# A change to a kernel

A Trainium2 kernel in Tile. Each change is traced through the code before it is run; then its result is given, and at the end why.

## The inputs

From the reference program:

~~~python
kernel_name = 'mk_seq_preln_d1_jaxref_r4_9ed6d1'
_drawn_inputs = setup_inputs
def setup_inputs(seed: int=0):
    np.random.seed(seed)
    _w = jnp.asarray
    def _L0_attn_setup():
        import jax, jax.numpy as jnp
        import numpy as np
        DIM = 256
        HEADS = 16
        DIM_HEAD = 64
        DIM_INNER = HEADS * DIM_HEAD
        def rms_norm(x, gamma):
            eps = 1e-12
            norm = jnp.maximum(jnp.linalg.norm(x, axis=-1, keepdims=True), eps)
            return x / norm * x.shape[-1] ** 0.5 * (gamma + 1.0)
        key = jax.random.key(seed)
        k1, k2, k3 = jax.random.split(key, 3)
        x = jax.random.normal(k1, (2, 512, DIM), dtype=jnp.float32)
        gamma = jnp.zeros((DIM,), dtype=jnp.float32)
        w_qkv = jax.random.normal(k2, (DIM, DIM_INNER * 3), dtype=jnp.float32) * DIM ** (-0.5)
        w_out = jax.random.normal(k3, (DIM_INNER, DIM), dtype=jnp.float32) * DIM_INNER ** (-0.5)
        return {'x': x, 'gamma': gamma, 'w_qkv': w_qkv, 'w_out': w_out}
    _L0_attn_in = _L0_attn_setup()
    def _L0_ffn_setup():
        import jax, jax.numpy as jnp
        import numpy as np
        NUM_EXPERTS = 8
        TOP_K = 2
        key = jax.random.key(seed)
        ks = jax.random.split(key, 4)
        B, S, H, F = (4, 1024, 256, 1024)
        x = jax.random.normal(ks[0], (B, S, H), dtype=jnp.float32)
        router_w = jax.random.normal(ks[1], (H, NUM_EXPERTS), dtype=jnp.float32) * 0.02
        w1 = jax.random.normal(ks[2], (H, F), dtype=jnp.float32) * 0.02
        b1 = jnp.zeros((F,), dtype=jnp.float32)
        w2 = jax.random.normal(ks[3], (F, H), dtype=jnp.float32) * 0.02
        b2 = jnp.zeros((H,), dtype=jnp.float32)
        return {'x': x, 'router_w': router_w, 'w1': w1, 'b1': b1, 'w2': w2, 'b2': b2}
    _L0_ffn_in = _L0_ffn_setup()
    _d = {'L0_attn_x': _L0_attn_in['x'], 'L0_attn_gamma': _L0_attn_in['gamma'], 'L0_attn_w_qkv': _L0_attn_in['w_qkv'], 'L0_attn_w_out': _L0_attn_in['w_out'], 'L0_ffn_router_w': _L0_ffn_in['router_w'], 'L0_ffn_w1': _L0_ffn_in['w1'], 'L0_ffn_b1': _L0_ffn_in['b1'], 'L0_ffn_w2': _L0_ffn_in['w2'], 'L0_ffn_b2': _L0_ffn_in['b2']}
    _x0 = _d['L0_attn_x']
    _d['L0_attn_x'] = jax.random.normal(jax.random.fold_in(jax.random.key(seed), 1), (8, 512, 256), dtype=_x0.dtype)
    del _x0
    return _d
def setup_inputs(seed=0):
    import zlib
    import numpy as np
    out = dict(_drawn_inputs(seed))
    spreads = {'L0_attn_gamma': (0.0, 0.416), 'L0_ffn_b1': (0.0, 0.1), 'L0_ffn_b2': (0.0, 0.1)}
    factors = {'L0_ffn_router_w': 8.0}
    for name, (base, spread) in spreads.items():
        noise = np.random.default_rng([zlib.crc32(name.encode()), seed]).standard_normal(out[name].shape)
        drawn = base * np.exp(spread * noise) if base else spread * noise
        out[name] = jnp.asarray(drawn.astype(out[name].dtype))
    for name, factor in factors.items():
        out[name] = (out[name] * factor).astype(out[name].dtype)
    return out
~~~

## The kernel

This version passes the check below. Parts that the changes do not touch are left out, as marked.

~~~python
from contextlib import ExitStack
from math import log
import concourse.bass as bass
import concourse.tile as tile
from concourse import mybir
from concourse.bass import ts
from concourse.masks import make_identity
from concourse._compat import with_exitstack
F32 = mybir.dt.float32
F32R = mybir.dt.float32r
F16 = mybir.dt.float16
U32 = mybir.dt.uint32
AF = mybir.ActivationFunctionType
ALU = mybir.AluOpType
AX = mybir.AxisListType
PSUM = bass.MemoryType.PSUM
DRAM = bass.MemoryType.DRAM
HEADS = 16
DH = 64
LN_EPS = 1e-5
NORM_EPS = 1e-12
P = 128
KEEP = False
PIN = 127
FREE = 1
RING = 4
SHIFT = 10
VW = 130
class Ordered:
    def __init__(self, tc, engine, on=False):
        self.tc, self.engine, self.on, self.last = tc, engine, on, None
    def __getattr__(self, name):
        method = getattr(self.engine, name)
        def issue(*args, **kw):
            i = method(*args, **kw)
            if self.on:
                if self.last is not None:
                    self.tc.add_manual_dep(
                        i.ins, self.last.name,
                        mybir.DependencyInfo(
                            mybir.DependencyClass.NoSync, mybir.DependencyReason.DATA
# ... lines 42 to 48 left out
    def __init__(self, tc):
        nc = tc.nc
        self.tensor = Ordered(tc, nc.tensor, True)
        self.vector, self.scalar = Ordered(tc, nc.vector), Ordered(tc, nc.scalar)
        self.gpsimd, self.sync = Ordered(tc, nc.gpsimd), Ordered(tc, nc.sync)
    def keep_order(self, on):
        for e in (self.vector, self.scalar, self.gpsimd, self.sync):
            e.on = on
# ... lines 57 to 70 left out
):
    nc = Core(tc)
    nc.keep_order(True)
    B, S, D = x.shape
    INNER = HEADS * DH
    NE = router_w.shape[1]
    NF = w1.shape[1] // P
    NT = S // P
    NC = D // P
    NP = HEADS // 2
    NTA = B * NT
    const = ctx.enter_context(tc.tile_pool(name="const", bufs=1))
    stat = ctx.enter_context(tc.tile_pool(name="stat", bufs=1))
    tiny = ctx.enter_context(tc.tile_pool(name="tiny", bufs=3))
    stage = ctx.enter_context(tc.tile_pool(name="stage", bufs=6))
    dram = ctx.enter_context(tc.tile_pool(name="dram", bufs=1, space=DRAM))
# ... lines 87 to 89 left out
    def load_x(b, queues=(nc.sync,)):
        xs[b] = const.tile([P, NT, D], F32, tag="x", name=f"x{b}", bufs=2)
        for i, q in enumerate(queues):
            rows = ts(i, NT // len(queues))
            q.dma_start(out=xs[b][:, rows, :], in_=xr[b][:, rows, :])
    def staged(name, src, eng, shape=(NC, 512)):
        t = stage.tile([P, *shape], F32, tag="stage", name=name)
        eng.dma_start(out=t, in_=src)
        return t
    wqkv_r = w_qkv.rearrange("(c p) f -> p c f", p=P)
    load_x(0, (nc.sync, nc.scalar))
    gam = const.tile([P, NC], F32, name="gam")
    nc.sync.dma_start(out=gam, in_=gamma.rearrange("(c p) -> p c", p=P))
    raw = {}
    for name, off, eng in (
        ("q0", 0, nc.scalar), ("k0", INNER, nc.sync), ("v0", 2 * INNER, nc.sync),
        ("v1", 2 * INNER + 512, nc.sync), ("q1", 512, nc.sync), ("k1", INNER + 512, nc.sync),
    ):
        raw[name] = staged(f"w_{name}", wqkv_r[:, :, off : off + 512], eng)
    load_x(1)
    w_r = const.tile([P, NC, NE], F32, name="w_r")
    nc.sync.dma_start(out=w_r, in_=router_w.rearrange("(c p) e -> p c e", p=P))
    b_1 = const.tile([P, NF], F32, name="b_1")
    nc.sync.dma_start(out=b_1, in_=b1.rearrange("(c p) -> p c", p=P))
    b_2 = const.tile([P, D], F32, name="b_2")
    nc.sync.dma_start(out=b_2, in_=b2.partition_broadcast(P))
    ident = const.tile([P, P], F32, name="ident")
    make_identity(tc.nc, ident)
    halves = const.tile([P, 2, NT], F32, name="halves")
    nc.vector.memset(halves[:, 0, :], -0.5)
    nc.vector.memset(halves[:, 1, :], 0.5)
    ones = const.tile([P, P], F32R, name="ones")
    nc.vector.memset(ones.bitcast(F32), 1.0)
    gam1 = const.tile([P, NC], F32, name="gam1")
    first = const.tile([P, 1], F32, name="first")
    nc.scalar.activation(first, ones[:, 0:1].bitcast(F32), AF.Exp)
    wqk = [const.tile([P, NC, HEADS, P], F32R, tag=f"big{i}", name=f"wqk{i}") for i in range(2)]
    wr = const.tile([P, NC, 2 * NE], F32R, name="wr")
    def split(hi, lo, src, eng):
        nc.scalar.copy(hi, src)
        eng.tensor_tensor(lo, src, hi.bitcast(F32), ALU.subtract)
    def part_qk(n, half, c):
        hs, cs = slice(half * 8, half * 8 + 8), ts("qk".index(n), DH)
        src = raw[f"{n}{half}"].rearrange("p c (h e) -> p c h e", e=DH)[:, c]
        return wqk[0][:, c, hs, cs], wqk[1][:, c, hs, cs], src
    x2d = [dram.tile([P, NT, D], F32, tag=f"x2_{b}", name=f"x2_{b}") for b in range(B)]
    yTd = [dram.tile([P, NC, 2, S], F32, tag=f"yT_{b}", name=f"yT_{b}") for b in range(B)]
    comb = stat.tile([P, B, NT], F32, name="comb")
    with ExitStack() as att:
        work = att.enter_context(tc.tile_pool(name="work", bufs=1))
        e_p = att.enter_context(tc.tile_pool(name="e", bufs=4))
        hl_p = att.enter_context(tc.tile_pool(name="hl", bufs=2))
        o_p = att.enter_context(tc.tile_pool(name="o", bufs=2))
        ps_a = att.enter_context(tc.tile_pool(name="ps_a", bufs=2, space=PSUM))
        ps_s = att.enter_context(tc.tile_pool(name="ps_s", bufs=2, space=PSUM))
        ps_o = att.enter_context(tc.tile_pool(name="ps_o", bufs=1, space=PSUM))
        ps_m = att.enter_context(tc.tile_pool(name="ps_m", bufs=3, space=PSUM))
        def ring(name):
            return [work.tile([P, S], F32R, tag=f"{name}{r}", name=f"{name}{r}") for r in range(RING)]
        KK, QQ, K1, QL = ring("KK"), ring("QQ"), ring("K1"), ring("QL")
        VT = [work.tile([P, HEADS, VW], F16, tag=f"VT{r}", name=f"VT{r}") for r in range(2 * NT)]
        wv = [work.tile([P, NC, INNER], F32R, tag=f"wv{i}", name=f"wv{i}") for i in range(2)]
        wo = [work.tile([P, NP, D], F32R, tag=f"wo{i}", name=f"wo{i}") for i in range(2)]
        MX = [work.tile([P, 32], F32, tag=f"MX{r}", name=f"MX{r}") for r in range(3)]
        xnT, O, OT, po, hl = {}, {}, {}, {}, {}
        def bank(name):
            return ps_m.tile([P, S], F32, tag="pm", name=name)
        scales, wsq = {}, {}
        def square_wv(c, j):
            if j not in wsq:
                wsq[j] = stage.tile([P, NC, 512], F32R, tag="stage", name=f"wsq{j}")
            nc.scalar.activation(
                wsq[j][:, c, :], raw[f"v{j}"][:, c, :], AF.Square, scale=gam1[:, c : c + 1]
            )
        def sum_wv():
            pn = bank("pn")
            for j in range(NP):
                for c in range(NC):
                    nc.tensor.matmul(
                        pn[:, 2 * j : 2 * j + 2], wsq[j // 4][:, c, ts(j % 4, P)], ones[:, 0:2],
                        start=(c == 0 and j == 0), stop=(c == NC - 1), skip_group_check=True,
                    )
            return pn[:, 0 : 2 * NP].rearrange("p (j two) -> p j two", two=2)[:, :, 0]
        def find_scales(pn):
            v = nc.vector
            n2 = stat.tile([P, NP], F32, name="n2")
            v.tensor_scalar(n2, pn, 1e-30, 1e36, ALU.max, ALU.min)
            u = stat.tile([P, NP], U32, name="u")
            v.tensor_scalar(u, n2.bitcast(U32), 23, None, ALU.logical_shift_right)
            v.tensor_scalar(u, u, 3, None, ALU.add)
            v.tensor_scalar(u, u, 1, None, ALU.logical_shift_right)
            s = stat.tile([P, NP], U32, name="s")
            v.tensor_scalar(s, u, -1, 202, ALU.mult, ALU.add)
            si = stat.tile([P, NP], U32, name="si")
            v.tensor_scalar(si, u, 52, None, ALU.add)
            v.tensor_scalar(s, s, 23, None, ALU.logical_shift_left)
            v.tensor_scalar(si, si, 23, None, ALU.logical_shift_left)
            scales["v"], scales["o"] = s.bitcast(F32), si.bitcast(F32)
        def spread_scales(j, eng):
            dg = stage.tile([P, 4, P], F32R, tag="stage", name=f"dg{j}")
            ps = bank(f"ps{j}")
            for i in range(4):
                k = 4 * j + i
                eng.tensor_scalar(dg[:, i, :], ident, scales["v"][:, k : k + 1], None, ALU.mult)
            for i in range(4):
                nc.tensor.matmul(ps[:, ts(i, P)], ones, dg[:, i, :], start=True, stop=True)
            return ps
        def scale_wv(c, j, ps):
            rv = raw[f"v{j}"][:, c, :]
            nc.vector.tensor_tensor(rv, rv, ps, ALU.mult)
        def split_wv(c, j, eng):
            cols = ts(j, 512)
            split(wv[0][:, c, cols], wv[1][:, c, cols], raw[f"v{j}"][:, c, :], eng)
        raw_o = {}
        def load_wo(j):
            wo_r = w_out.rearrange("(c p) d -> p c d", p=P)
            raw_o[j] = staged(f"w_o{j}", wo_r[:, ts(j, 4), :], nc.sync, (4, D))
        def split_wo(k):
            t = raw_o[k // 4][:, k % 4, :]
            nc.vector.tensor_scalar(t, t, scales["o"][:, k : k + 1], None, ALU.mult)
            split(wo[0][:, k, :], wo[1][:, k, :], t, nc.vector)
        def split_wr():
            hi, lo = wr[:, :, 0:NE], wr[:, :, NE : 2 * NE]
            split(hi, lo, w_r, nc.vector)
        norm1, norm2 = {}, {}
        def new_norm(norm, b, tag):
            norm[b] = [tiny.tile([P, NT], F32, tag=f"{n}{tag}", name=n) for n in ("nm", "ssq")]
        def square(nm, ssq, xt, t):
            sq = e_p.tile([P, D], F32, tag="e", name="sq")
            c = slice(t, t + 1)
            nc.scalar.activation(sq, xt[:, t, :], AF.Square, bias=nm[:, c], accum_out=ssq[:, c])
        def sums1(b, ts_):
            if b not in norm1:
                new_norm(norm1, b, 1)
            nm = norm1[b][0][:, ts_]
            nc.vector.tensor_reduce(nm, xs[b][:, ts_, :], AX.X, ALU.add)
            nc.vector.tensor_scalar_mul(nm, nm, -1.0 / D)
        def scale1(b):
            ssq = norm1[b][1]
            t = tiny.tile([P, 2, NT], F32, tag="pow1", name="pow1")
            nc.vector.tensor_scalar(t[:, 0, :], ssq, 1.0 / D, LN_EPS, ALU.mult, ALU.add)
            nc.vector.tensor_scalar_max(t[:, 1, :], ssq, 1e-30)
            nc.gpsimd.tensor_tensor(t, t, halves, ALU.pow)
            norm1[b] += [t[:, 1, :], t[:, 0, :]]
        def scale1_length(b):
            norm, rstd = norm1[b][2:]
            nc.vector.tensor_mul(norm, norm, rstd)
        def scale1_floor(b):
            nc.vector.tensor_scalar_max(norm1[b][2], norm1[b][2], NORM_EPS)
        def scale1_invert(b):
            nc.vector.reciprocal(norm1[b][2], norm1[b][2])
        def scale1_product(b):
            norm, rstd = norm1[b][2:]
            nc.vector.scalar_tensor_tensor(norm, rstd, float(D) ** 0.5, norm, ALU.mult, ALU.mult)
        SCALE1 = (scale1, scale1_length, scale1_floor, scale1_invert, scale1_product)
        xn = {}
        def normalize(norm, b, t, tag):
            if t == 0:
                xn[tag, b] = work.tile([P, NT, D], F32, tag="xn", name=f"{tag}{b}")
            nm, _, sc = norm[b][:3]
            c = slice(t, t + 1)
            nc.vector.tensor_scalar(
                xn[tag, b][:, t, :], xs[b][:, t, :], nm[:, c], sc[:, c], ALU.add, ALU.mult
            )
        def transpose_x(b, c):
            if c == 0:
                xnT[b] = work.tile([P, NC, 2, S], F32R, tag="xnT", name=f"xnT{b}")
            pt = bank("pt")
            for t in range(NT):
                nc.tensor.transpose(pt[:, ts(t, P)], xn["x", b][:, t, ts(c, P)], ident)
            g = gam1[:, c : c + 1]
            hi, lo = xnT[b][:, c, 0, :], xnT[b][:, c, 1, :]
            return (
                lambda: nc.scalar.activation(hi, pt, AF.Copy, scale=g),
                lambda: nc.vector.scalar_tensor_tensor(
                    lo, pt, g, hi.bitcast(F32), ALU.mult, ALU.subtract
                ),
            )
        PARTS = ((0, 0), (1, 0), (0, 1))
        def make_v(b, t, j):
            pm = bank("pv")
            k = 0
            for c in range(NC):
                for i, m in PARTS:
                    nc.tensor.matmul(
                        pm, xnT[b][:, c, i, ts(t, P)], wv[m][:, c, ts(j, 512)],
                        start=(k == 0), stop=(k == 3 * NC - 1),
                    )
                    k += 1
            vt = VT[(b % 2) * NT + t][:, 8 * j : 8 * j + 8, :]
            src = pm.rearrange("p (h e) -> p h e", e=DH)
            return (
                lambda: nc.scalar.copy(vt[:, :, 0:DH], src),
                lambda: nc.vector.tensor_tensor(
                    vt[:, :, DH + 2 : VW], src, vt[:, :, 0:DH], ALU.subtract
                ),
            )
        def qkv(g):
            b, h = divmod(g, HEADS)
            pm = bank("pqk")
            k = 0
            for c in range(NC):
                for i, m in PARTS:
                    nc.tensor.matmul(
                        pm, wqk[m][:, c, h, :], xnT[b][:, c, i, :],
                        start=(k == 0), stop=(k == 3 * NC - 1),
                    )
                    k += 1
            r = g % RING
            kk, qq, k1, ql = KK[r], QQ[r], K1[r], QL[r]
            def copy(dst, src):
                nc.sync.dma_start(out=dst.bitcast(F32), in_=src.bitcast(F32))
            def high():
                nc.scalar.copy(kk, pm)
                copy(qq[0:DH, :], kk[0:DH, :])
                copy(k1[0:DH, :], kk[DH:P, :])
                copy(qq[DH:P, :], kk[0:DH, :])
            def low():
                nc.vector.tensor_tensor(ql, pm, kk.bitcast(F32), ALU.subtract)
                copy(kk[0:DH, :], ql[DH:P, :])
            return high, low
        def find_max(g, t):
            r = g % RING
            pa = ps_a.tile([P, S], F32, tag="pa", name="pa")
            nc.tensor.matmul(pa, QQ[r][0:DH, ts(t, P)], K1[r][0:DH, :], start=True, stop=True)
            mx = MX[g % len(MX)]
            return lambda: nc.vector.tensor_reduce(
                mx[:, t : t + 1], pa, AX.X, ALU.max, negate=True
            )
        def place_max(g):
            mt = tiny.tile([32, P], F32, tag="mt", name=f"mt{g}")
            for i in range(4):
                nc.vector.transpose(mt[:, ts(i, 32)], MX[g % len(MX)][ts(i, 32), :])
            nc.vector.tensor_scalar_add(mt[0:NT, :], mt[0:NT, :], SHIFT * log(2.0) * DH**0.5)
            dst = QL[g % RING][DH : DH + 1, :].bitcast(F32)
            nc.sync.dma_start(out=dst.rearrange("o (t q) -> o t q", t=NT), in_=mt[0:NT, :])
        def scores(g, c):
            r = g % RING
            ps = ps_s.tile([P, S], F32, tag="ps", name="ps")
# ... lines 329 to 332 left out
            if c == 0:
                hl[g] = [
                    hl_p.tile([P, NT, S], F16, tag=f"e{i}", name=f"e{i}_{g}") for i in range(2)
                ]
            hi, lo = hl[g][0][:, c, :], hl[g][1][:, c, :]
            e = e_p.tile([P, S], F32, tag="e", name="e")
            def exp():
                nc.scalar.activation(e, ps, AF.Exp, scale=DH**-0.5)
                nc.scalar.activation(hi, ps, AF.Exp, scale=DH**-0.5)
            return exp, lambda eng: eng.tensor_tensor(lo, e, hi, ALU.subtract)
        def weigh(g, c):
            b, h = divmod(g, HEADS)
            if c == 0:
                po[g] = ps_o.tile([P, NT, P], F32, tag="po", name=f"po{g}")
# ... lines 347 to 357 left out
        def divide(g):
            h = g % HEADS
            hl.pop(g)
            rden = tiny.tile([P, NT, 1], F32, tag="rden", name="rden")
            nc.vector.reciprocal(rden, po[g][:, :, DH : DH + 1])
            if h % 2 == 0:
                O[g // 2] = o_p.tile([P, NT, P], F32, tag="O", name=f"O{g // 2}")
            nc.vector.tensor_tensor(
                O[g // 2][:, :, ts(h % 2, DH)], po.pop(g)[:, :, 0:DH],
                rden.to_broadcast([P, NT, DH]), ALU.mult,
            )
        def transpose_o(p):
            pt = bank("pot")
            for t in range(NT):
                nc.tensor.transpose(pt[:, ts(t, P)], O[p][:, t, :], ident)
            O.pop(p)
            OT[p] = stage.tile([P, 2, S], F32R, tag="stage", name=f"OT{p}")
            hi, lo = OT[p][:, 0, :], OT[p][:, 1, :]
            return (
                lambda: nc.scalar.copy(hi, pt),
                lambda: nc.vector.tensor_tensor(lo, pt, hi.bitcast(F32), ALU.subtract),
            )
        def project(b, half, t):
            pm = bank("pp")
            k = 0
# ... lines 383 to 396 left out
            def add():
                nc.vector.scalar_tensor_tensor(
                    xt, pm[:, :D], 1.0, xt, ALU.mult, ALU.add, accum_out=nm
                )
                nc.sync.dma_start(out=x2d[b][:, t, :], in_=xt)
                nc.vector.tensor_scalar_mul(nm, nm, -1.0 / D)
            return None, add
        def square1(b, t):
            square(*norm1[b][:2], xs[b], t)
        def square2(b, t):
            square(*norm2[b][:2], xs[b], t)
        def scale2(b):
            t = tiny.tile([P, NT], F32, tag="pow2", name="pow2")
            nc.vector.tensor_scalar(t, norm2[b][1], 1.0 / D, LN_EPS, ALU.mult, ALU.add)
            nc.gpsimd.tensor_tensor(t, t, halves[:, 0, :], ALU.pow)
            norm2[b].append(t)
        yTs, lgT = {}, {}
        def transpose_y(b, c):
# ... lines 415 to 417 left out
            yT = stage.tile([P, 2, S], F32R, tag="stage", name=f"yT{b}_{c}")
            yTs[b, c] = yT
            hi, lo = yT[:, 0, :], yT[:, 1, :]
            def high():
                nc.scalar.copy(hi, py)
                nc.sync.dma_start(out=yTd[b][:, c, 0], in_=hi.bitcast(F32))
            def low():
                nc.vector.tensor_tensor(lo, py, hi.bitcast(F32), ALU.subtract)
                nc.sync.dma_start(out=yTd[b][:, c, 1], in_=lo.bitcast(F32))
            return high, low
        def router_logits(b):
# ... lines 429 to 439 left out
            lgT[b] = e_p.tile([2 * NE, S], F32, tag="e", name="lgT")
            return lambda: nc.scalar.copy(lgT[b], pl[0 : 2 * NE, :]), None
        def transpose_logits(b):
            pr = bank("pr")
            for t in range(NT):
                nc.tensor.transpose(
                    pr[:, ts(t, 2 * NE)], lgT[b][:, ts(t, P)], ident[0 : 2 * NE, 0 : 2 * NE]
                )
            lg = tiny.tile([P, NT, 2 * NE], F32, tag="lg", name="lg")
            lgs[b] = lg
            return None, lambda: nc.vector.tensor_copy(lg, pr[:, 0 : NT * 2 * NE])
        lgs = {}
        def route(b):
            prob = tiny.tile([P, NT, NE], F32, tag="prob", name="prob")
            one = tiny.tile([P, NT, 1], F32, tag="one", name="one")
            best = tiny.tile([P, NT, 8], F32, tag="best", name="best")
            tops, v = best[:, :, 0:2], nc.vector
            ones8 = one.to_broadcast([P, NT, NE])
            def best_of(t):
                v.max(best[:, t, :], prob[:, t, :])
            return [
                lambda: v.tensor_tensor(
                    prob, lgs[b][:, :, 0:NE], lgs[b][:, :, NE : 2 * NE], ALU.add
                ),
                lambda: v.tensor_reduce(one, prob, AX.X, ALU.max),
                lambda: v.tensor_tensor(prob, prob, ones8, ALU.subtract),
                lambda: nc.scalar.activation(prob, prob, AF.Exp),
                lambda: v.tensor_reduce(one, prob, AX.X, ALU.add),
                lambda: v.reciprocal(one, one),
                lambda: v.tensor_tensor(prob, prob, ones8, ALU.mult),
                lambda: [best_of(t) for t in range(NT)],
                lambda: v.tensor_reduce(one, tops, AX.X, ALU.add),
                lambda: v.reciprocal(one, one),
                lambda: v.tensor_tensor(tops, tops, one.to_broadcast([P, NT, 2]), ALU.mult),
                lambda: v.tensor_reduce(comb[:, b, :], tops, AX.X, ALU.add),
            ]
        def both(fn, *args):
            for part in fn(*args):
                if part is not None:
                    part()
        for r in range(len(MX)):
            nc.gpsimd.memset(MX[r], 0.0)
        for r in range(RING):
            nc.gpsimd.memset(K1[r][DH : DH + 1, :].bitcast(F32), 1.0)
        for r in range(2 * NT):
            nc.gpsimd.memset(VT[r][:, :, DH : DH + 2], 1.0)
        for t in range(NT):
            sums1(0, slice(t, t + 1))
            square(*norm1[0], xs[0], t)
        nc.vector.tensor_scalar_add(gam1, gam, 1.0)
        scale1(0)
        for c in range(NC):
            split(*part_qk("q", 0, c), nc.vector)
        for c in range(NC):
            split(*part_qk("k", 0, c), nc.gpsimd)
        for fn in SCALE1[1:]:
            fn(0)
        for t in range(NT):
            normalize(norm1, 0, t, "x")
        for c in range(NC):
            square_wv(c, 0)
        for c in range(NC):
            both(transpose_x, 0, c)
        for c in range(NC):
            square_wv(c, 1)
        both(qkv, 0)
        pn = sum_wv()
        both(qkv, 1)
        find_scales(pn)
        for j in range(2):
            ps = spread_scales(j, nc.vector)
            for c in range(NC):
                scale_wv(c, j, ps)
            for c in range(NC):
                split_wv(c, j, (nc.vector, nc.gpsimd)[c])
        units = {}
        def at(slot, pos, fn, *args):
            units.setdefault((slot, pos), []).append((fn, args))
        bits = ([], [])
        def bit(row, slot, fn, *args):
            bits[row].append((slot, fn, args))
        def take(s, n=1):
            for row in bits:
                for _ in range(n):
                    if row and row[0][0] <= s:
                        _, fn, args = row.pop(0)
                        fn(*args)
        routes = {}
        def route_step(b, k):
            if k == 0:
                routes[b] = route(b)
            routes[b][k]()
        NH = B * HEADS
        for b in range(B):
            s0 = b * HEADS
            for p in range(NP - (b == B - 1)):
                at(s0 + 2 * p + 3, "a", transpose_o, b * NP + p)
            when = ((10, "a"), (10, "b"), (11, "b"), (12, "a"))
            if b == B - 1:
                when = ((12, "b"), (13, "b"), (14, "a"), (14, "b"))
            for t, (slot, pos) in enumerate(when):
                at(s0 + slot, pos, project, b, 0, t)
            for i in range(2 * NT):
                if b == 0:
                    at(-2 + i // 4, "b", make_v, b, i // 2, i % 2)
                else:
                    at(s0 - 3 + (i + 1) // 2, "ba"[i % 2], make_v, b, i // 2, i % 2)
            if b + 1 < B:
                for t, (slot, pos) in enumerate(((18, "a"), (18, "b"), (19, "b"), (20, "a"))):
                    at(s0 + slot, pos, project, b, 1, t)
                    bit(1, s0 + slot + (0.5 if pos == "a" else 1), square2, b, t)
                bit(1, s0 + 20.5, scale2, b)
                for t in range(NT):
                    bit(1, s0 + 20.5, normalize, norm2, b, t, "y")
                if b + 2 < B:
                    bit(1, s0 + 21, load_x, b + 2)
                for c in range(NC):
                    at(s0 + 23 + c, "ba"[c], transpose_y, b, c)
                at(s0 + 24, "b", router_logits, b)
                at(s0 + 26, "a", transpose_logits, b)
                for k in range(12):
                    bit(1, s0 + 26.5, route_step, b, k)
                for t in range(NT):
                    bit(0, s0 + 7, sums1, b + 1, slice(t, t + 1))
                    bit(0, s0 + 7, square1, b + 1, t)
                for fn in SCALE1:
                    bit(0, s0 + 7, fn, b + 1)
                for t in range(NT):
                    bit(0, s0 + 7, normalize, norm1, b + 1, t, "x")
                for c in range(NC):
                    at(s0 + 12, "ab"[c], transpose_x, b + 1, c)
        def run(slot, pos):
            later = []
            for fn, args in units.pop((slot, pos), []):
                parts = fn(*args)
                if slot < 0:
                    finish([parts])
                elif parts:
                    later.append(parts)
            return later
        def finish(later):
            for parts in later:
                for part in parts:
                    if part is not None:
                        part()
        yT, x2, hs, res, ffn_w, ffn_raw = {}, {}, {}, {}, {}, {}
        def load_w(n, j):
            if n not in ffn_w:
                shape = [P, 2, NC, NF * P] if n == 1 else [P, 2, NF, D]
                ffn_w[n] = const.tile(shape, F32R, tag=f"big{n - 1}", name=f"w{n}s")
            if n == 1:
                if j == 0:
                    ffn_raw[n] = work.tile([P, 2, NC, 512], F32, tag="xnT", name="w_1")
                t = ffn_raw[n][:, j]
                src = w1.rearrange("(c p) f -> p c f", p=P)[:, :, ts(j, 512)]
            else:
                pool, tag = ((const, "x"), (work, "xn"))[j]
                bufs = {"bufs": 2} if j == 0 else {}
                t = pool.tile([P, NT, D], F32, tag=tag, name=f"w_2{j}", **bufs)
                src = w2.rearrange("(c p) d -> p c d", p=P)[:, ts(j, 4), :]
            nc.sync.dma_start(out=t, in_=src)
            ffn_raw[n, j] = t
        def split_w(n, j, i, eng):
            w, t = ffn_w[n], ffn_raw[n, j]
            if n == 1:
                split(w[:, 0, i, ts(j, 512)], w[:, 1, i, ts(j, 512)], t[:, i, :], eng)
            else:
                r, q = slice(4 * j + 2 * i, 4 * j + 2 * i + 2), slice(2 * i, 2 * i + 2)
                split(w[:, 0, r, :], w[:, 1, r, :], t[:, q, :], eng)
        def load_y(b):
            yT[b] = []
            if b % 2:
                both_c = work.tile([P, NC, 2, S], F32R, tag="xnT", name=f"y_{b}")
            for c in range(NC):
                if b % 2:
                    t = both_c[:, c]
                else:
                    t = stage.tile([P, 2, S], F32R, tag="stage", name=f"y_{b}_{c}")
                nc.sync.dma_start(out=t.bitcast(F32), in_=yTd[b][:, c])
                yT[b].append(t)
        def load_x2(b):
            x2[b] = hl_p.tile([P, NT, D], F32, tag="e0", name=f"x2s_{b}")
            nc.sync.dma_start(out=x2[b], in_=x2d[b])
        def expand(b, f):
            if f < NT:
                t = work.tile([P, 2, S], F32R, tag=f"VT{b % 2 * NT + f}", name=f"h{b}_{f}")
                hs[b, f] = t[:, 0, :], t[:, 1, :]
            else:
                hs[b, f] = tuple(
                    work.tile([P, S], F32R, tag=f"{n}{f - NT}", name=f"{n}{b}_{f}")
                    for n in (("KK", "QQ"), ("K1", "QL"))[b % 2]
                )
            if f % 2 == 0:
                ph = ps_s.tile([P, S], F32, tag="ps", name="ph")
            else:
                ph = ps_a.tile([P, S], F32, tag="pa", name="ph")
# ... lines 636 to 643 left out
            h = e_p.tile([P, S], F32, tag="e", name="h")
            hi, lo = hs[b, f]
            def gelu():
                for dst in (h, hi):
                    nc.scalar.activation(dst, ph, AF.Gelu_apprx_tanh, bias=b_1[:, f : f + 1])
            return gelu, lambda: nc.vector.tensor_tensor(lo, h, hi.bitcast(F32), ALU.subtract)
        def contract(b, t):
            if t == 0:
                res[b] = hl_p.tile([P, NT, D], F32, tag="e1", name=f"res{b}")
# ... lines 653 to 661 left out
            r = res[b][:, t, :]
            nc.vector.tensor_tensor(r, pf[:, :D], b_2, ALU.add)
            nc.vector.scalar_tensor_tensor(
                r, r, comb[:, b, t : t + 1], x2[b][:, t, :], ALU.mult, ALU.add
            )
            nc.sync.dma_start(out=outr[b][:, t, :], in_=r)
        for j in range(2):
            at(NH - 4, "d", load_w, 1, j)
            at(NH - 4, "d", load_w, 2, j)
        for n in (1, 2):
            for j in range(2):
                for i in range(2):
                    if n == 1:
                        bit(1, NH - 2 + j * 0.5, split_w, n, j, i, nc.vector)
        at(NH - 1, "d", load_y, 0)
        for c in range(NC):
            bit(0, 0, split, *part_qk("q", 1, c), nc.vector)
            bit(0, 0, split, *part_qk("k", 1, c), nc.gpsimd)
        bit(0, 0, split_wr)
        for j in range(2):
            bit(0, 1, load_wo, j)
        for k in range(NP):
            bit(0, 2, split_wo, k)
        for row in bits:
            row.sort(key=lambda item: item[0])
        before, max3 = [], None
        for s in range(-2, NH + 1):
            if s == FREE:
                nc.keep_order(KEEP)
            if s == PIN:
                nc.keep_order(True)
            live = 0 <= s < NH
            ahead = 0 <= s + 2 < NH
            if live:
                exp0, low0 = scores(s, 0)
                exp1, low1 = scores(s, 1)
            if max3:
                max3()
                place_max(s + 1)
            finish(before)
            if live:
                exp0()
            if ahead:
                max0 = find_max(s + 2, 0)
            more = 1 < s + 3 < NH
            if more:
                high_qk, low_qk = qkv(s + 3)
# ... lines 709 to 732 left out
            if ahead:
                max2 = find_max(s + 2, 2)
            if 0 <= s - 1 < NH:
                for c in range(NT):
                    weigh(s - 1, c)
            if live:
                exp3()
                low3(nc.vector if s == NH - 1 else nc.gpsimd)
            if ahead:
                max2()
            take(s + 0.5)
            take(s + 0.5)
            run(s, "d")
            before = run(s, "b")
            if 0 <= s - 1 < NH:
                divide(s - 1)
            max3 = find_max(s + 2, 3) if ahead else None
            take(s + 0.7)
        finish(before)
        take(NH + 9, 99)
        b = B - 1
        tail = []
        for t in range(NT):
            tail += [(split_w, 2, t // 2, t % 2, nc.vector), (both, project, b, 1, t)]
        tail += [(square2, b, t) for t in range(NT)] + [(scale2, b), None, None]
        tail += [(normalize, norm2, b, t, "y") for t in range(NT)] + [None, None]
        for c in range(NC):
            tail += [(both, transpose_y, b, c), None]
        tail += [(both, router_logits, b), None, None, (both, transpose_logits, b), None]
        tail += [(route_step, b, k) for k in range(12)]
        nc.scalar.activation(first, ones[:, 0:1].bitcast(F32), AF.Gelu_apprx_tanh)
        first_rows = expand(0, 0)
        both(transpose_o, NH // 2 - 1)
        finish([first_rows])
        def step(fn, *args):
            fn(*args)
            if tail:
                item = tail.pop(0)
                if item is not None:
                    item[0](*item[1:])
        for bb in range(B + 1):
# ... lines 774 to 784 left out
_INS = [
# ... lines 786 to 788 left out
_OUTS = [((8, 512, 256), "float32")]
def kernel(**inputs):
# ... lines 791 to 796 left out
    arrays, args = {}, []
    for name in _INS:
        a = _np.ascontiguousarray(inputs[name])
        arrays[f"in_{name}_dram"] = a
        args.append(
            nc.dram_tensor(
# ... lines 803 to 805 left out
    for i, (shape, dtype) in enumerate(_OUTS):
        dt = _mybir.dt.from_np(_np.dtype(dtype))
        args.append(nc.dram_tensor(f"out_{i}_dram", shape, dt, kind="ExternalOutput").ap())
# ... lines 809 to 814 left out
~~~

## The check

Each version is built for the chip and then run in the instruction-level simulator with its race detector on. The run must end, and the outputs must be finite and agree with the reference within bounds. A version can fail by a data race, a semaphore race, a deadlock, NaN or inf, wrong values, a read of memory that it has not written, or a refusal by the build. The simulator fills memory that was never written with NaN and refuses most reads of bytes that still belong to an earlier tile. Tile gives a tile its slot at its first write; tiles of one tag take their slots in the order in which the code first writes them, while other ready work may be reordered; a deadlock over slots is found when the kernel is built.

## Change 1, to the kernel above

~~~diff
--- before.py
+++ after.py
@@ -22,7 +22,15 @@
 P = 128
 KEEP = False
 PIN = 127
-FREE = 1
+FREE = 3
+V1 = 4
+WARM = 40
+FIRST, LAST_FIRST, SECOND = (9.5, 10.5, 11.5, 12), (12.5, 13.5, 14, 14.5), (2, 3.5, 4, 5.5)
+V_LOW, V_HIGH = (-2.5, -1.5, -1, 0), (1.5, 6, 7, 8)
+YT, SUMS, SSTEP = 8, 7, 0
+L1 = 5
+S1 = 0
+LX, LW, LV, LB, F2 = 6, 4, 1, 21, 5
 RING = 4
 SHIFT = 10
 VW = 130
@@ -108,11 +116,12 @@
         raw[name] = staged(f"w_{name}", wqkv_r[:, :, off : off + 512], eng)
     load_x(1)
     w_r = const.tile([P, NC, NE], F32, name="w_r")
-    nc.sync.dma_start(out=w_r, in_=router_w.rearrange("(c p) e -> p c e", p=P))
     b_1 = const.tile([P, NF], F32, name="b_1")
-    nc.sync.dma_start(out=b_1, in_=b1.rearrange("(c p) -> p c", p=P))
     b_2 = const.tile([P, D], F32, name="b_2")
-    nc.sync.dma_start(out=b_2, in_=b2.partition_broadcast(P))
+    def load_small():
+        nc.sync.dma_start(out=w_r, in_=router_w.rearrange("(c p) e -> p c e", p=P))
+        nc.sync.dma_start(out=b_1, in_=b1.rearrange("(c p) -> p c", p=P))
+        nc.sync.dma_start(out=b_2, in_=b2.partition_broadcast(P))
     ident = const.tile([P, P], F32, name="ident")
     make_identity(tc.nc, ident)
     halves = const.tile([P, 2, NT], F32, name="halves")
@@ -122,12 +131,14 @@
     nc.vector.memset(ones.bitcast(F32), 1.0)
     gam1 = const.tile([P, NC], F32, name="gam1")
     first = const.tile([P, 1], F32, name="first")
+    cold = const.tile([P, 256], F16, name="cold")
+    nc.gpsimd.memset(cold, 0.0)
     nc.scalar.activation(first, ones[:, 0:1].bitcast(F32), AF.Exp)
     wqk = [const.tile([P, NC, HEADS, P], F32R, tag=f"big{i}", name=f"wqk{i}") for i in range(2)]
     wr = const.tile([P, NC, 2 * NE], F32R, name="wr")
     def split(hi, lo, src, eng):
         nc.scalar.copy(hi, src)
-        eng.tensor_tensor(lo, src, hi.bitcast(F32), ALU.subtract)
+        return lambda: eng.tensor_tensor(lo, src, hi.bitcast(F32), ALU.subtract)
     def part_qk(n, half, c):
         hs, cs = slice(half * 8, half * 8 + 8), ts("qk".index(n), DH)
         src = raw[f"{n}{half}"].rearrange("p c (h e) -> p c h e", e=DH)[:, c]
@@ -161,56 +172,59 @@
             nc.scalar.activation(
                 wsq[j][:, c, :], raw[f"v{j}"][:, c, :], AF.Square, scale=gam1[:, c : c + 1]
             )
-        def sum_wv():
-            pn = bank("pn")
-            for j in range(NP):
+        def sum_wv(j):
+            pn = bank(f"pn{j}")
+            for i in range(4):
                 for c in range(NC):
                     nc.tensor.matmul(
-                        pn[:, 2 * j : 2 * j + 2], wsq[j // 4][:, c, ts(j % 4, P)], ones[:, 0:2],
-                        start=(c == 0 and j == 0), stop=(c == NC - 1), skip_group_check=True,
+                        pn[:, 2 * i : 2 * i + 2], wsq[j][:, c, ts(i, P)], ones[:, 0:2],
+                        start=(c == 0 and i == 0), stop=(c == NC - 1), skip_group_check=True,
                     )
-            return pn[:, 0 : 2 * NP].rearrange("p (j two) -> p j two", two=2)[:, :, 0]
-        def find_scales(pn):
+            return None, lambda: find_scales(j, pn[:, 0:8].rearrange("p (i two) -> p i two", two=2))
+        def find_scales(j, pn):
             v = nc.vector
-            n2 = stat.tile([P, NP], F32, name="n2")
-            v.tensor_scalar(n2, pn, 1e-30, 1e36, ALU.max, ALU.min)
-            u = stat.tile([P, NP], U32, name="u")
+            n2 = stat.tile([P, 4], F32, name=f"n2_{j}")
+            v.tensor_scalar(n2, pn[:, :, 0], 1e-30, 1e36, ALU.max, ALU.min)
+            u = stat.tile([P, 4], U32, name=f"u_{j}")
             v.tensor_scalar(u, n2.bitcast(U32), 23, None, ALU.logical_shift_right)
             v.tensor_scalar(u, u, 3, None, ALU.add)
             v.tensor_scalar(u, u, 1, None, ALU.logical_shift_right)
-            s = stat.tile([P, NP], U32, name="s")
+            s = stat.tile([P, 4], U32, name=f"s_{j}")
             v.tensor_scalar(s, u, -1, 202, ALU.mult, ALU.add)
-            si = stat.tile([P, NP], U32, name="si")
+            si = stat.tile([P, 4], U32, name=f"si_{j}")
             v.tensor_scalar(si, u, 52, None, ALU.add)
             v.tensor_scalar(s, s, 23, None, ALU.logical_shift_left)
             v.tensor_scalar(si, si, 23, None, ALU.logical_shift_left)
-            scales["v"], scales["o"] = s.bitcast(F32), si.bitcast(F32)
-        def spread_scales(j, eng):
-            dg = stage.tile([P, 4, P], F32R, tag="stage", name=f"dg{j}")
+            scales[j] = s.bitcast(F32), si.bitcast(F32)
+        diag = {}
+        def place_scales(j):
+            diag[j] = stage.tile([P, 4, P], F32R, tag="stage", name=f"dg{j}")
+            for i in range(4):
+                nc.scalar.activation(
+                    diag[j][:, i, :], ident, AF.Copy, scale=scales[j][0][:, i : i + 1]
+                )
+        def spread_scales(j):
             ps = bank(f"ps{j}")
             for i in range(4):
-                k = 4 * j + i
-                eng.tensor_scalar(dg[:, i, :], ident, scales["v"][:, k : k + 1], None, ALU.mult)
-            for i in range(4):
-                nc.tensor.matmul(ps[:, ts(i, P)], ones, dg[:, i, :], start=True, stop=True)
-            return ps
+                nc.tensor.matmul(ps[:, ts(i, P)], ones, diag[j][:, i, :], start=True, stop=True)
+            return None, lambda: [scale_wv(c, j, ps) for c in range(NC)]
         def scale_wv(c, j, ps):
             rv = raw[f"v{j}"][:, c, :]
             nc.vector.tensor_tensor(rv, rv, ps, ALU.mult)
         def split_wv(c, j, eng):
             cols = ts(j, 512)
-            split(wv[0][:, c, cols], wv[1][:, c, cols], raw[f"v{j}"][:, c, :], eng)
+            return split(wv[0][:, c, cols], wv[1][:, c, cols], raw[f"v{j}"][:, c, :], eng)
         raw_o = {}
         def load_wo(j):
             wo_r = w_out.rearrange("(c p) d -> p c d", p=P)
             raw_o[j] = staged(f"w_o{j}", wo_r[:, ts(j, 4), :], nc.sync, (4, D))
         def split_wo(k):
             t = raw_o[k // 4][:, k % 4, :]
-            nc.vector.tensor_scalar(t, t, scales["o"][:, k : k + 1], None, ALU.mult)
-            split(wo[0][:, k, :], wo[1][:, k, :], t, nc.vector)
+            nc.vector.tensor_scalar(t, t, scales[k // 4][1][:, k % 4 : k % 4 + 1], None, ALU.mult)
+            return split(wo[0][:, k, :], wo[1][:, k, :], t, nc.vector)
         def split_wr():
             hi, lo = wr[:, :, 0:NE], wr[:, :, NE : 2 * NE]
-            split(hi, lo, w_r, nc.vector)
+            return split(hi, lo, w_r, nc.vector)
         norm1, norm2 = {}, {}
         def new_norm(norm, b, tag):
             norm[b] = [tiny.tile([P, NT], F32, tag=f"{n}{tag}", name=n) for n in ("nm", "ssq")]
@@ -477,6 +491,9 @@
             for part in fn(*args):
                 if part is not None:
                     part()
+        warm = bank("warm")
+        for i in range(WARM):
+            nc.tensor.matmul(warm[:, 0:256], cold[:, 0:P], cold, start=True, stop=True)
         for r in range(len(MX)):
             nc.gpsimd.memset(MX[r], 0.0)
         for r in range(RING):
@@ -488,42 +505,87 @@
             square(*norm1[0], xs[0], t)
         nc.vector.tensor_scalar_add(gam1, gam, 1.0)
         scale1(0)
-        for c in range(NC):
-            split(*part_qk("q", 0, c), nc.vector)
-        for c in range(NC):
-            split(*part_qk("k", 0, c), nc.gpsimd)
+        lows = [split(*part_qk("q", 0, c), nc.vector) for c in range(NC)]
+        lows += [split(*part_qk("k", 0, c), nc.gpsimd) for c in range(NC)]
+        for low in lows:
+            low()
         for fn in SCALE1[1:]:
             fn(0)
         for t in range(NT):
             normalize(norm1, 0, t, "x")
         for c in range(NC):
             square_wv(c, 0)
-        for c in range(NC):
-            both(transpose_x, 0, c)
+        parts = [transpose_x(0, c) for c in range(NC)]
+        for high, _ in parts:
+            high()
+        for _, low in parts:
+            low()
+        _, scales0 = sum_wv(0)
+        high0, low0 = qkv(0)
+        scales0()
+        for t in range(NT):
+            sums1(1, slice(t, t + 1))
+        high1, low1 = qkv(1)
+        high0()
+        place_scales(0)
+        low0()
+        _, scale0 = spread_scales(0)
+        high1()
+        for t in range(NT):
+            square1(1, t)
+        high2, low2 = qkv(2)
+        low1()
+        scale0()
+        lows = [split_wv(c, 0, (nc.vector, nc.gpsimd)[c]) for c in range(NC)]
+        for low in lows:
+            low()
+        maxes = [find_max(0, t) for t in range(2)]
+        v0 = make_v(0, 0, 0)
+        high2()
+        maxes[0]()
+        maxes[1]()
+        maxes = [find_max(0, t) for t in range(2, NT)]
+        v1 = make_v(0, 1, 0)
+        v0[0]()
+        maxes[0]()
+        maxes[1]()
+        place_max(0)
+        low2()
+        v0[1]()
+        max0 = find_max(1, 0)
+        v2 = make_v(0, 2, 0)
+        v1[0]()
+        max0()
+        v1[1]()
+        max1 = find_max(1, 1)
+        v3 = make_v(0, 3, 0)
+        v2[0]()
+        max1()
+        v2[1]()
+        max2 = find_max(1, 2)
+        max2()
+        max3 = find_max(1, 3)
         for c in range(NC):
             square_wv(c, 1)
-        both(qkv, 0)
-        pn = sum_wv()
-        both(qkv, 1)
-        find_scales(pn)
-        for j in range(2):
-            ps = spread_scales(j, nc.vector)
-            for c in range(NC):
-                scale_wv(c, j, ps)
-            for c in range(NC):
-                split_wv(c, j, (nc.vector, nc.gpsimd)[c])
         units = {}
         def at(slot, pos, fn, *args):
             units.setdefault((slot, pos), []).append((fn, args))
         bits = ([], [])
         def bit(row, slot, fn, *args):
             bits[row].append((slot, fn, args))
+        held = []
         def take(s, n=1):
+            last = held[:]
+            held.clear()
             for row in bits:
                 for _ in range(n):
                     if row and row[0][0] <= s:
                         _, fn, args = row.pop(0)
-                        fn(*args)
+                        rest = fn(*args)
+                        if rest:
+                            held.append(rest)
+            for rest in last:
+                rest()
         routes = {}
         def route_step(b, k):
             if k == 0:
@@ -534,47 +596,44 @@
             s0 = b * HEADS
             for p in range(NP - (b == B - 1)):
                 at(s0 + 2 * p + 3, "a", transpose_o, b * NP + p)
-            when = ((10, "a"), (10, "b"), (11, "b"), (12, "a"))
-            if b == B - 1:
-                when = ((12, "b"), (13, "b"), (14, "a"), (14, "b"))
-            for t, (slot, pos) in enumerate(when):
-                at(s0 + slot, pos, project, b, 0, t)
-            for i in range(2 * NT):
-                if b == 0:
-                    at(-2 + i // 4, "b", make_v, b, i // 2, i % 2)
-                else:
-                    at(s0 - 3 + (i + 1) // 2, "ba"[i % 2], make_v, b, i // 2, i % 2)
+            for t, slot in enumerate(FIRST if b < B - 1 else LAST_FIRST):
+                at(s0 + slot // 1, "ab"[slot % 1 > 0], project, b, 0, t)
+            for t in range(NT):
+                if b > 0:
+                    slot = V_LOW[t]
+                    at(s0 + slot // 1, "ab"[slot % 1 > 0], make_v, b, t, 0)
+                slot = V_HIGH[t] if b else V1 + t + 0.5
+                at(s0 + slot // 1, "ab"[slot % 1 > 0], make_v, b, t, 1)
             if b + 1 < B:
-                for t, (slot, pos) in enumerate(((18, "a"), (18, "b"), (19, "b"), (20, "a"))):
-                    at(s0 + slot, pos, project, b, 1, t)
-                    bit(1, s0 + slot + (0.5 if pos == "a" else 1), square2, b, t)
-                bit(1, s0 + 20.5, scale2, b)
+                for t, slot in enumerate(SECOND):
+                    at(s0 + 16 + slot // 1, "ab"[slot % 1 > 0], project, b, 1, t)
+                    bit(1, s0 + 16 + slot + 0.5, square2, b, t)
+                n = s0 + 16.5 + SECOND[-1]
+                bit(1, n, scale2, b)
                 for t in range(NT):
-                    bit(1, s0 + 20.5, normalize, norm2, b, t, "y")
+                    bit(1, n, normalize, norm2, b, t, "y")
                 if b + 2 < B:
-                    bit(1, s0 + 21, load_x, b + 2)
+                    bit(1, s0 + LB, load_x, b + 2)
                 for c in range(NC):
-                    at(s0 + 23 + c, "ba"[c], transpose_y, b, c)
-                at(s0 + 24, "b", router_logits, b)
-                at(s0 + 26, "a", transpose_logits, b)
+                    at(s0 + 16 + YT + c, "ba"[c], transpose_y, b, c)
+                at(s0 + 16 + YT + 1, "b", router_logits, b)
+                at(s0 + 16 + YT + 3, "a", transpose_logits, b)
                 for k in range(12):
-                    bit(1, s0 + 26.5, route_step, b, k)
+                    bit(1, s0 + 16 + YT + 3.5, route_step, b, k)
+                for t in range(NT if b else 0):
+                    bit(0, s0 + SUMS + SSTEP * t, sums1, b + 1, slice(t, t + 1))
+                    bit(0, s0 + SUMS + SSTEP * t, square1, b + 1, t)
+                for fn in SCALE1:
+                    bit(0, s0 + (SUMS if b else L1), fn, b + 1)
                 for t in range(NT):
-                    bit(0, s0 + 7, sums1, b + 1, slice(t, t + 1))
-                    bit(0, s0 + 7, square1, b + 1, t)
-                for fn in SCALE1:
-                    bit(0, s0 + 7, fn, b + 1)
-                for t in range(NT):
-                    bit(0, s0 + 7, normalize, norm1, b + 1, t, "x")
+                    bit(0, s0 + (SUMS if b else L1), normalize, norm1, b + 1, t, "x")
                 for c in range(NC):
                     at(s0 + 12, "ab"[c], transpose_x, b + 1, c)
         def run(slot, pos):
             later = []
             for fn, args in units.pop((slot, pos), []):
                 parts = fn(*args)
-                if slot < 0:
-                    finish([parts])
-                elif parts:
+                if parts:
                     later.append(parts)
             return later
         def finish(later):
@@ -602,10 +661,12 @@
         def split_w(n, j, i, eng):
             w, t = ffn_w[n], ffn_raw[n, j]
             if n == 1:
-                split(w[:, 0, i, ts(j, 512)], w[:, 1, i, ts(j, 512)], t[:, i, :], eng)
+                return split(w[:, 0, i, ts(j, 512)], w[:, 1, i, ts(j, 512)], t[:, i, :], eng)
             else:
                 r, q = slice(4 * j + 2 * i, 4 * j + 2 * i + 2), slice(2 * i, 2 * i + 2)
-                split(w[:, 0, r, :], w[:, 1, r, :], t[:, q, :], eng)
+                return split(w[:, 0, r, :], w[:, 1, r, :], t[:, q, :], eng)
+        def both_w(*args):
+            split_w(*args)()
         def load_y(b):
             yT[b] = []
             if b % 2:
@@ -677,15 +738,21 @@
         for c in range(NC):
             bit(0, 0, split, *part_qk("q", 1, c), nc.vector)
             bit(0, 0, split, *part_qk("k", 1, c), nc.gpsimd)
-        bit(0, 0, split_wr)
+        bit(0, 3, split_wr)
+        at(S1, "b", sum_wv, 1)
+        bit(1, S1 + 1.1, place_scales, 1)
+        at(S1 + 1, "b", spread_scales, 1)
+        for c in range(NC):
+            bit(1, S1 + 2.1, split_wv, c, 1, (nc.vector, nc.gpsimd)[c])
         for j in range(2):
-            bit(0, 1, load_wo, j)
+            at(LW + LV * j, "d", load_wo, j)
+        at(3, "d", load_small)
         for k in range(NP):
-            bit(0, 2, split_wo, k)
+            bit(0, F2, split_wo, k)
         for row in bits:
             row.sort(key=lambda item: item[0])
-        before, max3 = [], None
-        for s in range(-2, NH + 1):
+        before = [v3]
+        for s in range(NH + 1):
             if s == FREE:
                 nc.keep_order(KEEP)
             if s == PIN:
@@ -750,10 +817,11 @@
             take(s + 0.7)
         finish(before)
         take(NH + 9, 99)
+        take(NH + 9)
         b = B - 1
         tail = []
         for t in range(NT):
-            tail += [(split_w, 2, t // 2, t % 2, nc.vector), (both, project, b, 1, t)]
+            tail += [(both_w, 2, t // 2, t % 2, nc.vector), (both, project, b, 1, t)]
         tail += [(square2, b, t) for t in range(NT)] + [(scale2, b), None, None]
         tail += [(normalize, norm2, b, t, "y") for t in range(NT)] + [None, None]
         for c in range(NC):
~~~

### Trace

1. The diff, hunk by hunk.
 - Constants: `FREE` goes from 1 to 3. Slot tables `FIRST`, `LAST_FIRST`, `SECOND`, `V_LOW`, `V_HIGH` and scalars such as `LB = 21`, `F2 = 5`, `L1 = 5` appear.
 - Loads: the DMAs into `w_r`, `b_1`, `b_2` move into `load_small()`.
 - `cold` (F16, 512 bytes per partition) is new. `split` now issues the high copy and returns the low subtract.
 - `sum_wv`, `find_scales`, `place_scales`, `spread_scales` work per half `j`, using tags `stage` and `pm`.
 - Prologue: `WARM` matmuls into a `pm` bank, then an unrolled start with `qkv` 0 to 2, `find_max` 0 and 1, and `make_v(0, t, 0)`.
 - `take` keeps returned closures in `held` until the next `take`.
 - Slots of `project`, `make_v`, `square2`, `normalize`, `transpose_y` and routing move.
 - `split_w`, `both_w`: the tail calls the closure at once.
 - Late bits: `split_wr` at 3, `load_small` at `(3, "d")`, `load_wo` at 4 and 5, `split_wo` at 5. The loop starts at 0 with `before = [v3]`.

2. PSUM tag `pm` (3 slots) through the prologue, TensorE always in program order. The writes run: warm, pt, pt, pn0, pqk0, pqk1, ps0, pqk2, pv0, pv1, pv2, pv3. Is each fourth allocation preceded by the consumers of the one three back? pn0 follows warm, whose only accessors are matmuls. pqk0 and pqk1 follow both `high()` and `low()` of the transposes. ps0 follows `scales0()`. pqk2 follows `high0()` and `low0()`. pv0 follows `high1()` and `low1()`, pv1 follows `scale0()`, pv2 follows `low2()`, pv3 follows `v0[1]()`. No cycle. Tag `pa` (2 slots): two maxima are consumed before the next two are made, and so on up to `find_max(1, 3)`.

3. Tag `stage` (6 slots): q0, k0, v0, v1, q1, k1 fill it. wsq0 needs one release: the low subtract of q0 is issued earlier on VectorE. dg0 can take k0's slot, whose low subtracts are on GpSimd, also earlier. wsq1 comes after `sum_wv(0)`, `spread_scales(0)` and the v0 split, so several slots are free. This closes without a cycle.

4. Does the loop start in the right state? At s = 0 `max3` is `find_max(1, 3)`, so `place_max(1)` runs; `place_max(0)` ran in the prologue. `more` at s = 0 gives `qkv(3)`, and 0, 1, 2 are done. `weigh(0, c)` at s = 1 needs VT heads 0 to 7 for all t: v0 to v2 have finished, and `finish(before)` at s = 0 runs v3. High heads: `make_v(0, t, 1)` at (4..7, "b"), the last finished at s = 8, while `weigh(8)` is at s = 9. Closed.

5. Fractional keys: `slot // 1` of -2.5 is -3.0 and `% 1` is 0.5, so b = 1 gets key (13.0, "b"), which hashes equal to (13, "b"). `transpose_x(1, 1)` at (12, "b") is finished at the start of slot 13, before that `make_v`. Holds.

6. `load_x(b + 2)` is at s0 + 21, but `SECOND[-1] = 5.5` puts `square2(b, 3)`, `scale2` and `normalize` at s0 + 22. Could the new x tile take the slot of `xs[b]` too early? The tag has 2 slots and the tile of batch b is released only after all its accessors, the later normalize among them. Nothing in that normalize depends on the load, and ordering of the sync queue is off after slot 3 (until 127; with b = 5, the last load, slot 101). The load just waits.

7. Second scale half: `sum_wv(1)` at (0, "b") returns its closure through `before`, so `find_scales(1, ...)` runs at the start of s = 1. `place_scales` is the bit at 1.1, taken at 1.5 at the latest, before `spread_scales` at (1, "b"). `scale_wv` runs at the start of s = 2, and `split_wv` is at 2.1. Each reader follows its writer.

8. `w_r`: who writes it before `split_wr` reads it? The only write is now `nc.sync.dma_start(out=w_r, ...)` inside `load_small`, called solely through `at(3, "d", load_small)`. The reader is `bit(0, 3, split_wr)`, which issues `nc.scalar.copy(hi, src)` with `src` = `w_r`.
 Row 0 after the sort: four splits at 0, then `split_wr` at 3, then the items at 5. Slot 0 has at least three takes (0.5, 0.5, 0.7) and slot 1 supplies the fourth at the latest, so `split_wr` heads row 0 from slot 1 on at the latest. Slot 2 ends with `take(2.7)`, and 3 <= 2.7 is false.
 In slot 3 the printed tail of the loop is: `take(s + 0.5)`, `take(s + 0.5)`, `run(s, "d")`. The first `take(3.5)` satisfies 3 <= 3.5 and calls `split_wr`, at the latest. The second `take(3.5)` runs the held low subtract, which also reads `w_r`. Only then does `run(3, "d")` trace the DMA.

9. Could something rescue that order? Tile derives dependencies from the order in which accesses are traced. With the read traced first, the DMA becomes a write after a read, so it is held behind the copy instead of the copy behind it. Free order from slot 3 on cannot turn that round. Lines 709 to 732 are left out; further takes there can only bring `split_wr` forward. A second `run` of "d" there would leave the printed one with nothing to do, and no printed line suggests one. `w_r` sits in `const` under its own name with one slot and no memset, and no earlier code touches it. In the earlier version the load stood near the top, ahead of every bit.

10. Neighbours of the same kind. `b_1` is first read by `gelu` after the loop, `b_2` in `contract`, both after slot 3. `load_wo` at (4, "d") and (5, "d") precedes `split_wo`: row 0 at slot 5 has nine items (five of `SCALE1`, four `normalize`) in front of it. With at least three takes a slot, the first `split_wo` comes no earlier than several takes in; even at six takes a slot it lands in slot 6, after both loads. A rate of nine before `run(5, "d")` would be needed to touch k = 0, and that half was loaded at slot 4. These are fine.

11. Weighing. Steps 2 to 7 and 10 close. Step 8 is certain on every schedule: the router weights are copied into `wr` before any write to `w_r` is traced. The first symptom is a read of bytes nobody has written, which precedes any NaN that would spread through `router_logits` into `comb` and the output. A build complaint about a tile read without a write, or a slot that is never given, is a lesser possibility. The forecast is a read of unwritten memory.

Verdict before the run: it reads memory that it has not written, or goes out of bounds (chance of passing: 4 in 100).

### Result

The version read memory that it had not written, or went out of bounds.

~~~text
RuntimeError: Attempt to read data for sbuf tensor w_r_88 (id: 15) accessed memory that's uninitialized
~~~

## Trying a fix

Step 8 of the trace found this fault: the message's `w_r_88` is the tile `w_r`, copied by `split_wr` before `load_small` writes it. A repair has to put the reader in a slot after 3; key 4 does so and leaves the delayed load where the change put it.

~~~diff
--- before.py
+++ after.py
@@ -739,5 +739,5 @@
             bit(0, 0, split, *part_qk("q", 1, c), nc.vector)
             bit(0, 0, split, *part_qk("k", 1, c), nc.gpsimd)
-        bit(0, 3, split_wr)
+        bit(0, 4, split_wr)
         at(S1, "b", sum_wv, 1)
         bit(1, S1 + 1.1, place_scales, 1)
~~~

No take of slot 3 reaches key 4, so `run(3, "d")` traces the three loads first and both reads in `split_wr` wait for the one into `w_r`. Row 0 holds nothing else between 3 and 5, so the split and its held subtract should clear in slot 4, far ahead of `router_logits` at slot 25. Bits at 5 keep their places. The remaining risk is a second fault, in slots, deadlock or left-out lines, that this early read hid. Chance of passing: 86 in 100.

The patched version passed the check.

The pass confirms that with key 4 the split reads router weights already loaded. The patch cures the fault by moving the reader one slot later and leaves the delayed load alone; it was not run on a chip. "has to put the reader in a slot after 3" is false: among the printed takes, key 3.6 is first met by `take(3.7)`, after `run(3, "d")`, and `at(2, "d", load_small)` would also do.

## Why change 1 failed

A read is ordered behind a load only if the load is traced first; traced later, the load becomes a write that waits for the read. The rule follows from Tile's tracing in code order. Before the change the load stood near the top, ahead of every bit.

On a chip too, by the code's order the split takes whatever SBUF held, and the router logits come out wrong (not run).

The trace in hindsight. The forecast was right, by the reported cause. Step 8 decided it, by setting the two takes of 3.5 ahead of `run(s, "d")`; step 9 drew the dependency direction. One count is false: step 10 says that nine takes before `run(5, "d")` would touch k = 0, but nine items of row 0 stand in front of the first `split_wo`, so it takes a tenth; its conclusion stands.

Step 8's three takes per slot rest on the printed end of the loop; takes in the left-out lines 709 to 732 could only move the read earlier. Step 9's remark on a second `run` of "d" also touched those lines, and the result settles that doubt. Step 10 left the rate of takes open; the patched version keeps `F2 = 5` with loads at 4 and 5 and passes.

To carry over. When a load is moved from the kernel's start into a slot schedule, compare the position of its call within the slot with every take that can run its reader; equal slot numbers do not put the write first.
